# A change to a kernel

A Trainium2 kernel in Tile for eight cores. Each change is traced through the code before it is run; then its result is given, and at the end why.

## The inputs

From the reference program:

~~~python
kernel_name = 'mk_macaron_d1_jaxref_r4_d8c627'
~~~

The reference program's inputs, by name, type and shape, before any split over the cores:

~~~text
L0_attn_resid: bfloat16 [4, 1024, 512]
L0_attn_norm_w: bfloat16 [512]
L0_attn_W_skip: bfloat16 [512, 1024]
L0_attn_W_in: bfloat16 [512, 1024]
L0_attn_conv_w: bfloat16 [4, 1, 1024]
L0_attn_conv_b: bfloat16 [1024]
L0_attn_W_delta_1: bfloat16 [1024, 128]
L0_attn_W_delta_2: bfloat16 [128, 1024]
L0_attn_b_delta_2: bfloat16 [1024]
L0_attn_W_B: bfloat16 [1024, 16]
L0_attn_W_C: bfloat16 [1024, 16]
L0_attn_A_log: bfloat16 [1024, 16]
L0_attn_W_D: bfloat16 [1024]
L0_attn_W_out: bfloat16 [1024, 512]
L0_ffn_W_up: bfloat16 [2048, 512]
L0_ffn_W_gate: bfloat16 [2048, 512]
L0_ffn_W_down: bfloat16 [512, 2048]
~~~

## The kernel

This version passes the check below.

~~~python
import numpy as np
import concourse.bass as bass
from concourse import mybir
bf = mybir.dt.bfloat16
f32 = mybir.dt.float32
A = mybir.AluOpType
AF = mybir.ActivationFunctionType
AX = mybir.AxisListType
RG = [list(range(8))]
mybir_sbuf = bass.MemoryType.SB
AB = ("core_a", "core_b")
ABH = ("core_a", "core_b", "hbm")
CHUNKS = [(0, 256), (256, 256), (512, 256), (768, 256)]
NE = 4
NS = 16
CLAG = 1
LAG = 4
START = 2
TURNS = 2
SLACK = 0.3
QUEUE = 2.0
BIAS = 0.8
HB = 6
NA = 5
AHEAD = 4
def input_shard_spec():
    return {
        "L0_attn_resid": (AB, None, None),
        "L0_attn_W_skip": (None, "hbm"),
        "L0_attn_W_in": (None, "hbm"),
        "L0_attn_conv_w": (None, None, "hbm"),
        "L0_attn_conv_b": ("hbm",),
        "L0_attn_W_delta_1": ("hbm", None),
        "L0_attn_W_delta_2": (None, "hbm"),
        "L0_attn_b_delta_2": ("hbm",),
        "L0_attn_W_B": ("hbm", None),
        "L0_attn_W_C": ("hbm", None),
        "L0_attn_A_log": ("hbm", None),
        "L0_attn_W_D": ("hbm",),
        "L0_attn_W_out": ("hbm", None),
        "L0_ffn_W_up": (ABH, None),
        "L0_ffn_W_gate": (ABH, None),
        "L0_ffn_W_down": (None, ABH),
    }
class Plan:
    def __init__(self):
        self.written, self.read, self.free, self.last = {}, {}, {}, 0.0
        self.slots, self.links = {}, 0.0
    def done_with(self, name, eng=None):
        return max([0.0] + [t for d in (self.written, self.read) for e, t in d.get(name, {}).items() if e is not eng])
    def ready(self, name, eng=None):
        return max([0.0] + [t - (0.07 if e is eng else 0.0) for e, t in self.written.get(name, {}).items()])
    def psum(self, pool, tag, bufs):
        def tile(shape, dtype, name, tag=tag):
            t = pool.tile(shape, dtype, name=name, tag=tag)
            used = self.slots.setdefault(tag, [])
            new = t[:].tensor.name
            if len(used) >= bufs:
                used.sort(key=self.done_with)
                self.free[new] = self.done_with(used.pop(0))
            used.append(new)
            return t
        return tile
TABLE = {AF.Exp: 0, AF.Tanh: 0, AF.Softplus: 1}
class Planned:
    def __init__(self, plan, eng, cost):
        self.plan, self.eng, self.cost, self.t, self.table = plan, eng, cost, 0.0, 0
    def __getattr__(self, name):
        f = getattr(self.eng, name)
        def issue(*args, **kw):
            plan = self.plan
            aps = [a for a in (*args, *kw.values()) if isinstance(a, bass.AP)]
            dst = kw["out"] if "out" in kw else args[0]
            srcs = [a for a in aps if a is not dst]
            cols = 1
            for d in dst.shape[1:]:
                cols *= d
            new = dst.tensor.name
            begin = max([self.t, plan.free.get(new, 0.0), plan.done_with(new, self)] + [plan.ready(a.tensor.name, self) for a in srcs])
            end = begin + self.cost(name, cols, dst, srcs)
            if name == "activation" and args[2] in TABLE and TABLE[args[2]] != self.table:
                self.table = TABLE[args[2]]
                end += 1.28
            self.t = end
            plan.written.setdefault(new, {})[self] = end + 0.17
            for a in srcs:
                plan.read.setdefault(a.tensor.name, {})[self] = end + 0.1
            plan.last = max(plan.last, end + 0.17)
            return f(*args, **kw)
        return issue
def vector_cost(name, cols, dst, srcs):
    if name == "tensor_tensor_scan":
        return 0.05 + 0.00208 * cols
    fast = all(a.space == mybir_sbuf and a.dtype == bf for a in (dst, *srcs) if a.shape[-1] > 1)
    if fast and name in ("tensor_tensor", "tensor_copy", "tensor_scalar"):
        return 0.06 + (0.00052 if name == "tensor_tensor" else 0.0004 if name == "tensor_scalar" else 0.00026) * cols
    if name == "tensor_reduce" and cols == 1:
        return 1.13
    if name == "bn_stats":
        return 0.6
    return 0.06 + 0.00105 * cols
def scalar_cost(name, cols, dst, srcs):
    return (0.06 if name == "copy" else 0.18) + 0.00082 * cols
def gpsimd_cost(name, cols, dst, srcs):
    return 0.15 + 0.00195 * cols
def tensor_cost(name, cols, dst, srcs):
    return 0.01 + 0.00044 * cols if name == "matmul" else 0.107
def kernel(tc, ins, outs):
    nc = tc.nc
    plan = Plan()
    V, G = Planned(plan, nc.vector, vector_cost), Planned(plan, nc.gpsimd, gpsimd_cost)
    S, P = Planned(plan, nc.scalar, scalar_cost), Planned(plan, nc.tensor, tensor_cost)
    out = outs[0]
    E = mybir.EngineType
    with (
        tc.sbuf_pool(name="const", bufs=1) as cp,
        tc.sbuf_pool(name="work", bufs=2) as wp,
        tc.sbuf_pool(name="hp", bufs=3) as hp,
        tc.psum_pool(name="ps", bufs=4) as ps,
        tc.psum_pool(name="psb", bufs=3) as psb,
        tc.psum_pool(name="psy", bufs=1) as psy,
        tc.manual_schedule(engines={E.PE, E.Activation, E.DVE, E.Pool}),
    ):
        psw = plan.psum(ps, "w", 4)
        psu = plan.psum(psb, "ub", 3)
        psp = plan.psum(psy, "y", 1)
        def arrival(t):
            plan.last = max(plan.last, plan.ready(t[:].tensor.name))
        def warm(until):
            k = int((until - P.t) / 0.44)
            if k > 0:
                spare = psu([128, 512], f32, name="spare", tag="ub")
                for _ in range(k):
                    P.matmul(spare[:], ident[:], ident[:].unsqueeze(1).broadcast_to([128, 4, 128]), start=True, stop=True)
                P.t = until
        def exchange_time(dst, src):
            cols = 1
            for d in src.shape[1:]:
                cols *= d
            G.t = max(G.t, plan.ready(src.tensor.name)) + 0.1
            plan.links = max(plan.links, G.t + 0.5) + 0.0057 * cols
            plan.written.setdefault(dst.tensor.name, {})["links"] = plan.links + 0.65
        def allgather(dst, src):
            exchange_time(dst, src)
            with tc.collective(replica_groups=RG, shared_outs=[dst], sems=1) as cc:
                inc = cc.remote_dma_broadcast_einops(
                    dst, src, remote_sem=cc.sems[0], repeat="R p f -> S p R f")
                cc.wait_inc(cc.sems[0], inc, acquire=[dst])
        ta = wp.tile([128, 8, 512], bf, name="ta", tag="rv", bufs=2)
        tb = wp.tile([128, 8, 512], bf, name="tb", tag="rv", bufs=2)
        tq1 = wp.tile([128, 2048], bf, name="tq1", tag="dB", bufs=4)
        tq2 = wp.tile([128, 2048], bf, name="tq2", tag="dB", bufs=4)
        wu = ta[:, 0:2, :]
        wg = ta[:, 2:4, :]
        wd = ta[:, 4:6, :].rearrange("p a (b e) -> p (a b) e", e=256)
        junk = ta[:, 6:8, :].rearrange("p a d -> p (a d)")
        nc.sync.dma_start(out=wu, in_=ins["L0_ffn_W_up"].rearrange("(a p) d -> p a d", p=128))
        nc.scalar.dma_start(out=wg, in_=ins["L0_ffn_W_gate"].rearrange("(a p) d -> p a d", p=128))
        nc.sync.dma_start(out=wd, in_=ins["L0_ffn_W_down"].rearrange("(a p) e -> p a e", p=128))
        alog = cp.tile([128, 4, 16], bf, name="alog")
        cbm = cp.tile([128, 512], bf, name="cbm")
        G.memset(cbm[:], 0.0)
        vrow = wp.tile([8, 512], bf, name="vrow", tag="yg", bufs=2)
        def small_loads():
            nc.sync.dma_start(out=vrow[0:4, :], in_=ins["L0_attn_conv_w"].rearrange("k o e -> k (o e)"))
            nc.sync.dma_start(out=vrow[4:5, :], in_=ins["L0_attn_conv_b"][:].unsqueeze(0))
            nc.sync.dma_start(out=vrow[5:6, :], in_=ins["L0_attn_b_delta_2"][:].unsqueeze(0))
            nc.sync.dma_start(out=vrow[6:7, :], in_=ins["L0_attn_W_D"][:].unsqueeze(0))
            nc.sync.dma_start(out=vrow[7:8, :], in_=ins["L0_attn_norm_w"][:].unsqueeze(0))
            nc.sync.dma_start(out=cbm[0:1, :], in_=ins["L0_attn_conv_b"][:].unsqueeze(0))
            nc.sync.dma_start(out=alog[:], in_=ins["L0_attn_A_log"].rearrange("(a p) e -> p a e", p=128))
        par_sp = nc.sync.partition_id() % 2
        xs = []
        resid = ins["L0_attn_resid"]
        for c, (st, L) in enumerate(CHUNKS):
            T = L // 2
            xc = cp.tile([128, 512], bf, name=f"x{c}")
            nc.sync.dma_start(
                out=xc[0:T, :], in_=resid[0, st:st + L, :].rearrange("(j t) d -> j t d", j=2)[bass.ds(par_sp, 1), :, :].rearrange("j t d -> (j t) d"))
            xs.append(xc)
            if c == 1:
                small_loads()
        pb_v = (nc.vector.partition_id() // 2) * 2
        mate_v = pb_v + (nc.vector.partition_id() + 1) % 2
        mine_pe = nc.tensor.partition_id() % 2
        other_pe = (nc.tensor.partition_id() + 1) % 2
        ident = cp.tile([128, 128], bf, name="ident")
        idn = nc.inline_tensor(np.eye(128, dtype=np.float32))
        nc.gpsimd.dma_start(out=ident[:], in_=idn[:])
        ones = cp.tile([128, 128], f32, name="ones")
        G.memset(ones[:], 1.0)
        negh = cp.tile([128, 2], f32, name="negh")
        G.memset(negh[:], -0.5)
        onesb = cp.tile([128, 1], bf, name="onesb")
        bcp = cp.tile([128, 2, 128], bf, name="bcp")
        abuf = [cp.tile([128, 512], f32, name=f"a{i}") for i in range(NA)]
        G.memset(onesb[:], 1.0)
        G.memset(bcp[:], 0.0)
        for at in abuf:
            G.memset(at[:], 0.0)
        for t, at in [(ta, 2.7), (ident, 4.7)] + [(x, 4.4 + 0.4 * i) for i, x in enumerate(xs)]:
            plan.written[t[:].tensor.name] = {"load": at}
        G.t, S.t = 2.0, 4.3
        stats = cp.tile([128, 3], f32, name="stats")
        V.tensor_reduce(out=stats[:, 0:1], in_=wu.rearrange("p a d -> p (a d)"), op=A.add, axis=AX.X, apply_absolute_value=True)
        S.activation(junk, wg.rearrange("p a d -> p (a d)"), AF.Abs, accum_out=stats[:, 1:2])
        V.tensor_reduce(out=stats[:, 2:3], in_=wd.rearrange("p a d -> p (a d)"), op=A.add, axis=AX.X, apply_absolute_value=True)
        stall = cp.tile([128, 8, 3], f32, name="stall")
        allgather(stall[:], stats[:])
        win = cp.tile([128, 4, 512], bf, name="win")
        w1 = cp.tile([128, 4, 128], bf, name="w1")
        wbc = cp.tile([128, 4, 32], bf, name="wbc")
        def early_loads():
            nc.scalar.dma_start(out=win[:], in_=ins["L0_attn_W_in"].rearrange("(a p) e -> p a e", p=128))
            nc.scalar.dma_start(out=w1[:], in_=ins["L0_attn_W_delta_1"].rearrange("(a p) e -> p a e", p=128))
        raws = []
        for iw, (w, na, nb) in enumerate(((wu, 2, 4), (wg, 2, 4), (wd, 4, 2))):
            pt = psw([128, 1024], bf, name="pt", tag="w")
            for b_ in range(nb):
                for a_ in range(na):
                    k_ = b_ * na + a_ if iw == 2 else a_ * nb + b_
                    P.transpose(pt[:, k_ * 128:(k_ + 1) * 128], w[:, a_, b_ * 128:(b_ + 1) * 128], ident[:])
            raw = tb[:, iw * 2:iw * 2 + 2, :].rearrange("p a d -> p (a d)")
            S.copy(raw, pt[:])
            raws.append(raw)
            if iw == 1:
                early_loads()
        tot = cp.tile([128, 3], f32, name="tot")
        scl = cp.tile([128, 3], f32, name="scl")
        thr = cp.tile([128, 3], f32, name="thr")
        nthr = cp.tile([128, 3], f32, name="nthr")
        fs = cp.tile([128, 1], f32, name="fs")
        def scales():
            pst = psw([128, 24], f32, name="pst", tag="w")
            P.matmul(pst[:], ones[:], stall[:].rearrange("p r k -> p (r k)"), start=True, stop=True)
            V.tensor_reduce(out=tot[:], in_=pst[:].rearrange("p (r k) -> p k r", k=3), op=A.add, axis=AX.X)
            V.tensor_scalar(out=scl[:], in0=tot[:], scalar1=1.0 / (2048 * 512), scalar2=1e-8, op0=A.mult, op1=A.add)
            V.tensor_scalar(out=thr[:], in0=scl[:], scalar1=0.5, scalar2=None, op0=A.mult)
            V.tensor_scalar(out=nthr[:], in0=scl[:], scalar1=-0.5, scalar2=None, op0=A.mult)
        def folded_scales():
            V.tensor_scalar(out=fs[:], in0=scl[:, 0:1], scalar1=scl[:, 1:2], scalar2=0.25, op0=A.mult, op1=A.mult)
            V.tensor_scalar(out=fs[:], in0=fs[:], scalar1=scl[:, 2:3], scalar2=None, op0=A.mult)
            V.tensor_scalar(out=sgu[:], in0=scl[:, 0:1], scalar1=0.5, scalar2=None, op0=A.mult)
        sgu = cp.tile([128, 1], f32, name="sgu")
        q1 = tq1[:]
        q2 = tq2[:, 0:1024]
        wq1 = [[cp.tile([128, 8, 512], bf, name=f"wq1{a_}{k}") for k in range(2)] for a_ in range(2)]
        wq2 = [cp.tile([128, 8, 512], bf, name=f"wq2{a_}") for a_ in range(2)]
        def quant(dst, src, tmp, k):
            V.tensor_scalar(out=tmp, in0=src, scalar1=nthr[:, k:k + 1], scalar2=None, op0=A.is_lt)
            V.scalar_tensor_tensor(out=dst, in0=src, scalar=thr[:, k:k + 1], in1=tmp, op0=A.is_gt, op1=A.subtract)
        def quantized_weights(then):
            dsts = [wq1[a_][k] for a_ in range(2) for k in range(2)] + wq2
            with tc.collective(replica_groups=RG, shared_outs=[d[:] for d in dsts], sems=6) as cc:
                incs = []
                for i, d in enumerate(dsts):
                    if i == 2:
                        then()
                    if i < 4:
                        a_, k = i // 2, i % 2
                        src = q1[:, i * 512:(i + 1) * 512]
                        quant(src, raws[k][:, a_ * 512:(a_ + 1) * 512], (junk, tq2[:, 1024:2048])[k][:, a_ * 512:(a_ + 1) * 512], k)
                    else:
                        a_ = i - 4
                        src = q2[:, a_ * 512:(a_ + 1) * 512]
                        quant(src, raws[2][:, a_ * 512:(a_ + 1) * 512], tb[:, 6 + a_, :], 2)
                    exchange_time(d[:], src)
                    incs.append(cc.remote_dma_broadcast_einops(d[:], src, remote_sem=cc.sems[i], repeat="R p f -> S p R f"))
                for sem, inc, d in zip(cc.sems, incs, dsts):
                    cc.wait_inc(sem, inc, acquire=[d[:]])
        vt = cp.tile([128, 4, 8], f32, name="vt")
        wsk = cp.tile([128, 4, 512], bf, name="wsk")
        w2 = cp.tile([128, 512], bf, name="w2")
        wout = cp.tile([128, 4, 512], bf, name="wout")
        A3 = cp.tile([128, 4, 16], f32, name="A3")
        dgw = cp.tile([128, 4, 4, 128], bf, name="dgw")
        dgD = cp.tile([128, 4, 128], bf, name="dgD")
        wD = cp.tile([128, 4], f32, name="wD")
        hst = cp.tile([128, 4, 16], bf, name="hst")
        def columns():
            pv = psw([128, 4, 8], bf, name="pv", tag="w")
            for a_ in range(4):
                P.transpose(pv[:, a_, :], vrow[:, a_ * 128:(a_ + 1) * 128], ident[0:8, 0:8])
            S.copy(vt[:], pv[:])
            S.activation(A3[:], alog[:], AF.Exp)
        def diagonals():
            V.tensor_scalar(out=wD[:], in0=vt[:, :, 6], scalar1=0.5, scalar2=None, op0=A.mult)
            for et in range(NE):
                for k in range(4):
                    V.tensor_scalar(out=dgw[:, et, k, :], in0=ident[:], scalar1=vt[:, et, k:k + 1], scalar2=None, op0=A.mult)
                V.tensor_scalar(out=dgD[:, et, :], in0=ident[:], scalar1=wD[:, et:et + 1], scalar2=None, op0=A.mult)
            V.tensor_scalar(out=A3[:], in0=A3[:], scalar1=-1.0, scalar2=None, op0=A.mult)
        def late_loads():
            nc.scalar.dma_start(out=wbc[:, :, 0:16], in_=ins["L0_attn_W_B"].rearrange("(a p) e -> p a e", p=128))
            nc.scalar.dma_start(out=wbc[:, :, 16:32], in_=ins["L0_attn_W_C"].rearrange("(a p) e -> p a e", p=128))
            nc.scalar.dma_start(out=wsk[:], in_=ins["L0_attn_W_skip"].rearrange("(a p) e -> p a e", p=128))
            nc.scalar.dma_start(out=w2[:], in_=ins["L0_attn_W_delta_2"][:, :])
            nc.scalar.dma_start(out=wout[:], in_=ins["L0_attn_W_out"].rearrange("(a p) e -> p a e", p=128))
        def scale_in():
            for a_ in range(4):
                V.tensor_scalar(out=win[:, a_, :], in0=win[:, a_, :], scalar1=vt[:, a_, 7:8], scalar2=None, op0=A.mult)
            G.tensor_scalar(out=w1[:], in0=w1[:], scalar1=0.5, scalar2=None, op0=A.mult)
            G.tensor_scalar(out=wbc[:, :, 0:16], in0=wbc[:, :, 0:16], scalar1=0.5, scalar2=None, op0=A.mult)
            G.tensor_scalar(out=wbc[:, :, 16:32], in0=wbc[:, :, 16:32], scalar1=0.25, scalar2=None, op0=A.mult)
        def scale_skip():
            for a_ in range(4):
                V.tensor_scalar(out=wsk[:, a_, :], in0=wsk[:, a_, :], scalar1=vt[:, a_, 7:8], scalar2=None, op0=A.mult)
        def stats_of(x, T, both=False):
            bs = wp.tile([128, 6], f32, name="bs", tag="bs")
            V.bn_stats(bs[:T], x)
            mv = wp.tile([128, 8], f32, name="mv", tag="mv")
            V.bn_aggr(mv[:T, 0:2], bs[:T])
            V.tensor_scalar(out=mv[:T, 2:3], in0=mv[:T, 1:2], scalar1=1e-5, scalar2=None, op0=A.add)
            if both:
                V.tensor_scalar(out=mv[:T, 3:4], in0=mv[:T, 1:2], scalar1=1.0 + 1e-5, scalar2=1e-10, op0=A.mult, op1=A.add)
            k = 2 if both else 1
            rs = wp.tile([128, 4], f32, name="rs", tag="rs")
            G.tensor_tensor(out=rs[:T, 0:k], in0=mv[:T, 2:2 + k], in1=negh[:T, 0:k], op=A.pow)
            return mv, rs
        def minus_mean(mv, rs, T):
            G.tensor_scalar(out=rs[:T, 2:3], in0=mv[:T, 0:1], scalar1=rs[:T, 0:1], scalar2=-1.0, op0=A.mult, op1=A.mult)
        def transposed(xn, dst, T):
            pt = psw([128, 4, 128], bf, name="ptx", tag="w")
            for k in range(4):
                P.transpose(pt[:, k, 0:T], xn[:T, k * 128:(k + 1) * 128], ident[0:T, 0:T])
            yield
            S.copy(dst.rearrange("p (k t) -> p k t", k=4), pt[:, :, 0:T])
            yield
        busy = []
        def ffn(x, res, T, spare=False, early=False, quick=False, first=False):
            xn = wp.tile([128, 512], bf, name="xn", tag="xn")
            mv, rs = stats_of(x[:T], T)
            if not quick:
                minus_mean(mv, rs, T)
            yield
            if quick:
                V.tensor_scalar(out=xn[:T], in0=x[:T], scalar1=mv[:T, 0:1], scalar2=rs[:T, 0:1], op0=A.subtract, op1=A.mult)
            else:
                S.activation(xn[:T], x[:T], AF.Identity, scale=rs[:T, 0:1], bias=rs[:T, 2:3])
            yield
            if spare:
                hid = wp.tile([128, 16, 128], bf, name="hid", tag="cr", bufs=2)
            else:
                hid = wp.tile([128, 16, 128], bf, name="hid", tag="hid", bufs=1)
            def needs(t):
                if first:
                    plan.last = 0.01
                arrival(t)
            bank, tag = (psu, "ub") if spare else (psw, "w")
            W, gn = 512, 512 // T
            xT = wp.tile([128, 512], bf, name="xT", tag="xT")
            yield from transposed(xn, xT[:, 0:4 * T], T)
            needs(wq1[0][0])
            while not early and busy:
                yield
            busy.append(1)
            def mm(g, k, pp):
                for i in range(gn):
                    mt = g * gn + i
                    for dk in range(4):
                        P.matmul(pp[:, i * T:(i + 1) * T], wq1[mt // 8][k][:, mt % 8, dk * 128:(dk + 1) * 128], xT[:, dk * T:(dk + 1) * T], start=(dk == 0), stop=(dk == 3))
            def combine(g, th, pu, pg):
                vv = wp.tile([128, 512], bf, name="vv", tag="vv")
                V.scalar_tensor_tensor(out=vv[:, 0:W], in0=th[:, 0:W], scalar=1.0, in1=pu[:, 0:W], op0=A.add, op1=A.mult)
                V.tensor_tensor(out=hid[:, g * gn:(g + 1) * gn, 0:T], in0=vv[:, 0:W].rearrange("p (m t) -> p m t", t=T),
                                in1=pg[:, 0:W].rearrange("p (m t) -> p m t", t=T), op=A.mult)
            prev = None
            for g in range(16 // gn):
                if prev:
                    combine(g - 1, *prev)
                    if early:
                        yield
                if first and g == 0:
                    warm(plan.ready(wq1[0][0][:].tensor.name))
                pu = bank([128, 512], f32, name="pu", tag=tag)
                mm(g, 0, pu)
                needs(wq1[g * gn // 8][1])
                yield
                th = wp.tile([128, 512], bf, name="th", tag="th")
                S.activation(th[:, 0:W], pu[:, 0:W], AF.Tanh, scale=sgu[:])
                pg = bank([128, 512], f32, name="pg", tag=tag)
                mm(g, 1, pg)
                needs(wq2[0] if g + 1 == 16 // gn else wq1[(g + 1) * gn // 8][0])
                yield
                prev = (th, pu, pg)
            combine(16 // gn - 1, *prev)
            pd = bank([128, 512], f32, name="pd", tag=tag)
            for mt in range(16):
                P.matmul(pd[:T], hid[:, mt, 0:T], wq2[mt // 8][:, mt % 8, :], start=(mt == 0), stop=(mt == 15))
                if mt % 4 == 3:
                    if mt == 7:
                        needs(wq2[1])
                    yield
            V.scalar_tensor_tensor(out=res[:T], in0=pd[:T], scalar=fs[:T], in1=x[:T], op0=A.mult, op1=A.add)
            busy.pop()
        state = {}
        def stA(c):
            st, L = CHUNKS[c]
            T = L // 2
            cs = state.setdefault(c, {})
            x1 = wp.tile([128, 512], f32, name="x1", tag="x1", bufs=4)
            yield from ffn(xs[c], x1, T, c == 1, c <= 1, c <= 1, c == 0)
            mv, rs = stats_of(x1[:T], T, both=True)
            minus_mean(mv, rs, T)
            G.tensor_scalar(out=rs[:T, 3:4], in0=rs[:T, 0:1], scalar1=1.0, scalar2=None, op0=A.add)
            yield
            xr = wp.tile([128, 512], bf, name="xr", tag="xn")
            V.tensor_scalar(out=xr[:T], in0=x1[:T], scalar1=mv[:T, 0:1], scalar2=rs[:T, 1:2], op0=A.subtract, op1=A.mult)
            yield
            s1 = wp.tile([128, 512], bf, name="s1", tag="s1", bufs=1)
            yield from transposed(xr, s1[:, 0:4 * T], T)
            rv = wp.tile([128, 8, 4 * T], bf, name="rv", tag="rv", bufs=2)
            allgather(rv[:], s1[:, 0:4 * T])
            S.activation(x1[:T], x1[:T], AF.Identity, scale=rs[:T, 3:4], bias=rs[:T, 2:3])
            cs["xy"] = x1
            arrival(rv)
            yield
            xp = wp.tile([128, 4, L + 4], bf, name="xp", tag="xp")
            if c == 0:
                V.memset(xp[:, :, 0:4], 0.0)
            else:
                Lp = CHUNKS[c - 1][1]
                V.tensor_copy(xp[:, :, 0:4], state[c - 1]["xp"][:, :, Lp:Lp + 4])
            cs["xp"] = xp
            V.tensor_copy(
                xp[:, :, 4:L + 4].rearrange("p k (j t) -> p j k t", j=2),
                rv[:, bass.ds(pb_v, 2), :].rearrange("p j (k t) -> p j k t", k=4))
            yield
        def stB(c):
            st, L = CHUNKS[c]
            cs = state[c]
            NJ = L // 128
            xp = cs["xp"]
            xi = wp.tile([128, 4, L], bf, name="xi", tag="xi")
            sk = wp.tile([128, 4, L], bf, name="sk", tag="sk")
            cs["sk"], cs["xi"] = sk, xi
            def silu2(dst, pp, name):
                fl = pp[:].rearrange("p a l -> p (a l)")
                th = wp.tile([128, 2 * L], bf, name=name, tag="th")
                S.activation(th[:], fl, AF.Tanh, scale=0.5)
                yield
                V.scalar_tensor_tensor(out=dst.rearrange("p a l -> p (a l)"), in0=th[:], scalar=1.0, in1=fl, op0=A.add, op1=A.mult)
            def inproj(et):
                px = psw([128, L + 4], f32, name="px", tag="w")
                for dk in range(4):
                    P.matmul(px[:], win[:, dk, et * 128:(et + 1) * 128], xp[:, dk, :], start=(dk == 0), stop=(dk == 3))
                return px
            def conv(et, pc, xe):
                o = pc[:, et % 2, :]
                P.matmul(o, cbm[:, et * 128:(et + 1) * 128], onesb[:].broadcast_to([128, L]), start=True, stop=False)
                for k in range(4):
                    P.matmul(o, dgw[:, et, k, :], xe[:, k + 1:k + 1 + L], start=False, stop=(k == 3))
            px, pend, pc = inproj(0), None, None
            yield
            for et in range(NE):
                xe = wp.tile([128, L + 4], bf, name="xe", tag="xe")
                S.copy(xe[:], px[:])
                if et + 1 < NE:
                    px = inproj(et + 1)
                yield
                if et % 2 == 0:
                    pc = psw([128, 2, L], f32, name="pc", tag="w")
                conv(et, pc, xe)
                if et % 2 == 1:
                    yield
                    yield from silu2(xi[:, et - 1:et + 1, :], pc, "thc")
            yield
            M = L + 32 * NJ
            s2 = wp.tile([128, M], bf, name="s2", tag="s2")
            p1 = psw([128, M], f32, name="p1", tag="w")
            for et in range(NE):
                P.matmul(p1[:, 0:L], w1[:, et, :], xi[:, et, :], start=(et == 0), stop=(et == 3))
            for j in range(NJ):
                for et in range(NE):
                    P.matmul(p1[:, L + j * 32:L + 32 + j * 32], xi[:, et, j * 128:(j + 1) * 128], wbc[:, et, :], start=(et == 0), stop=(et == 3))
            yield
            S.copy(s2[:], p1[:])
            r2v = wp.tile([128, 8, M], bf, name="r2v", tag="r2v", bufs=1)
            allgather(r2v[:], s2[:])
            def skip(h2):
                pk = psw([128, 2, L], f32, name="pk", tag="w")
                for e2 in range(2):
                    et = h2 * 2 + e2
                    for dk in range(4):
                        P.matmul(pk[:, e2, :], wsk[:, dk, et * 128:(et + 1) * 128], xp[:, dk, 4:], start=(dk == 0), stop=(dk == 3))
                yield
                yield from silu2(sk[:, h2 * 2:h2 * 2 + 2, :], pk, "thk")
            if c > 0:
                yield from skip(0)
                yield from skip(1)
            arrival(r2v)
            yield
            d1 = wp.tile([128, L], bf, name="d1", tag="d1")
            V.tensor_tensor(out=d1[:].unsqueeze(1), in0=r2v[:, bass.ds(pb_v, 1), 0:L], in1=r2v[:, bass.ds(pb_v + 1, 1), 0:L], op=A.add)
            V.tensor_tensor(out=bcp[:, 0:NJ, 0:32].unsqueeze(1), in0=r2v[:, bass.ds(pb_v, 1), L:M].rearrange("p r (j n) -> p r j n", j=NJ),
                            in1=r2v[:, bass.ds(pb_v + 1, 1), L:M].rearrange("p r (j n) -> p r j n", j=NJ), op=A.add)
            yield
            pzs = []
            for h2 in range(2):
                pz = psw([128, 2, L], f32, name="pz", tag="w")
                for e2 in range(2):
                    et = h2 * 2 + e2
                    P.matmul(pz[:, e2, :], w2[:, et * 128:(et + 1) * 128], d1[:], start=True, stop=True)
                pzs.append(pz)
            pct = psw([16, L], bf, name="pct", tag="w")
            for j in range(NJ):
                P.transpose(pct[:, j * 128:(j + 1) * 128], bcp[:, j, 16:32], ident[:])
            dB = [wp.tile([128, 16, 128], bf, name="dB", tag="dB", bufs=4) for _ in range(NJ)]
            cs["dB"] = dB
            def diag_b(j, n):
                if c == 0 and n < 8:
                    for m in range(n, n + 4):
                        V.tensor_scalar(out=dB[j][:, m, :], in0=ident[:], scalar1=bcp[:, j, m:m + 1], scalar2=None, op0=A.mult)
                else:
                    G.tensor_tensor(out=dB[j][:, n:n + 4, :], in0=ident[:].unsqueeze(1).broadcast_to([128, 4, 128]),
                                    in1=bcp[:, j, n:n + 4].unsqueeze(2).broadcast_to([128, 4, 128]), op=A.mult)
            ct = wp.tile([16, L], bf, name="ct", tag="ct", bufs=1)
            cr = wp.tile([128, 16, L], bf, name="cr", tag="cr", bufs=2)
            def spread_c():
                cd = nc.dram_tensor(f"c_rows{c}", [16, L], bf)
                nc.sync.dma_start(out=cd[:, :], in_=ct[:])
                nc.sync.dma_start(out=cr[:], in_=cd[:, :].unsqueeze(0).broadcast_to([128, 16, L]))
                cs["cr"] = cr
            if c == 0:
                V.tensor_copy(ct[:], pct[:])
                spread_c()
                dl = wp.tile([128, 4, L], bf, name="dl", tag="dl")
                u = wp.tile([128, 4, L], bf, name="u", tag="u", bufs=1)
                uT = wp.tile([128, NJ, 512], bf, name="uT", tag="uT")
                pt = psw([128, NJ, 512], bf, name="ptu", tag="w")
                for et in range(NE):
                    S.activation(dl[:, et, :], pzs[et // 2][:, et % 2, :], AF.Softplus, bias=vt[:, et, 5:6])
                cs["dl"] = dl
                for n in (8, 12):
                    for j in range(NJ):
                        diag_b(j, n)
                yield
                for j in range(NJ):
                    diag_b(j, 0)
                def transposed_u(ets):
                    for et in ets:
                        for j in range(NJ):
                            P.transpose(pt[:, j, et * 128:(et + 1) * 128], u[:, et, j * 128:(j + 1) * 128], ident[:])
                V.tensor_tensor(out=u[:, 0, :], in0=dl[:, 0, :], in1=xi[:, 0, :], op=A.mult)
                transposed_u([0])
                for j in range(NJ):
                    diag_b(j, 4)
                V.tensor_copy(uT[:, :, 0:128], pt[:, :, 0:128])
                V.tensor_tensor(out=u[:, 1:4, :], in0=dl[:, 1:4, :], in1=xi[:, 1:4, :], op=A.mult)
                cs["uT"] = uT
                prep(0)
                prep(1)
                transposed_u([1, 2, 3])
                V.tensor_copy(uT[:, :, 128:512], pt[:, :, 128:512])
                cs["uT"] = uT
                cs["ready"] = True
                yield
                yield from skip(0)
                yield from skip(1)
                return
            diag_b(0, 0)
            if NJ > 1:
                diag_b(1, 0)
            yield
            dl = wp.tile([128, 4, L], bf, name="dl", tag="dl")
            diag_b(0, 4)
            if NJ > 1:
                diag_b(1, 4)
            yield
            for et in range(NE):
                S.activation(dl[:, et, :], pzs[et // 2][:, et % 2, :], AF.Softplus, bias=vt[:, et, 5:6])
            cs["dl"] = dl
            S.copy(ct[:], pct[:])
            spread_c()
            yield
            diag_b(0, 8)
            if NJ > 1:
                diag_b(1, 8)
            yield
            u = wp.tile([128, 4, L], bf, name="u", tag="u", bufs=1)
            V.tensor_tensor(out=u[:], in0=dl[:], in1=xi[:], op=A.mult)
            diag_b(0, 12)
            if NJ > 1:
                diag_b(1, 12)
            yield
            uT = wp.tile([128, NJ, 512], bf, name="uT", tag="uT")
            pt = psw([128, NJ, 512], bf, name="ptu", tag="w")
            for j in range(NJ):
                for et in range(NE):
                    P.transpose(pt[:, j, et * 128:(et + 1) * 128], u[:, et, j * 128:(j + 1) * 128], ident[:])
            if c > 0:
                e0 = wp.tile([128, 4, 16], f32, name="e0", tag="e0", bufs=2)
                V.tensor_tensor(out=e0[:], in0=A3[:], in1=dl[:, :, 0:1].broadcast_to([128, 4, 16]), op=A.mult)
                cs["e0"] = e0
            yield
            S.copy(uT[:], pt[:])
            cs["uT"] = uT
            if c > 0:
                S.activation(e0[:], e0[:], AF.Exp)
            cs["ready"] = True
            yield
        NCH = len(CHUNKS)
        items = [(c, et, n0, 512 // L) for c, (st, L) in enumerate(CHUNKS) for et in range(NE) for n0 in range(0, NS, 512 // L)]
        live = {}
        def prep(i):
            c, et, n0, m = items[i]
            L = CHUNKS[c][1]
            cs = state[c]
            if c > 0 and n0 == 0:
                v0 = wp.tile([128, 16], bf, name="v0", tag="v0")
                V.tensor_tensor(out=v0[:], in0=cs["e0"][:, et, :], in1=hst[:, et, :], op=A.mult)
                cs["v0"] = v0
            ub = psu([128, m, L], f32, name="ub", tag="ub")
            NJ = L // 128
            for j in range(NJ):
                P.matmul(ub[:, :, j * 128:(j + 1) * 128], cs["uT"][:, j, et * 128:(et + 1) * 128], cs["dB"][j][:, n0:n0 + m, :],
                         start=True, stop=(j == NJ - 1 > 0 or c == 0))
                if j == 0 and c > 0:
                    P.matmul(ub[:, :, 0:1], ident[:], cs["v0"][:, n0:n0 + m].unsqueeze(2), start=False, stop=True)
            live[i] = ub
        def decay(i):
            c, et, n0, m = items[i]
            L = CHUNKS[c][1]
            at = abuf[i % NA][:].rearrange("p (n l) -> p n l", l=L)
            if et == 0 and n0 < m * NA and c > 0 and CHUNKS[c - 1][1] != L:
                V.memset(at[:, :, 0:1], 0.0)
            for k in range(m):
                S.activation(at[:, k, 1:L], state[c]["dl"][:, et, 1:L], AF.Exp, scale=A3[:, et, n0 + k:n0 + k + 1])
        def accum(i):
            c, et, n0, m = items[i]
            cs = state[c]
            L = CHUNKS[c][1]
            if n0 == 0:
                cs["py"] = psp([128, L], f32, name="py", tag="y")
                P.matmul(cs["py"][:], dgD[:, et, :], cs["xi"][:, et, :], start=True, stop=False)
            hc = live.pop(("hc", i))
            for k in range(m):
                P.matmul(cs["py"][:], ident[:], hc[:, k, :], start=False, stop=(n0 + k == NS - 1))
        def gate(i):
            c, et, n0, m = items[i]
            cs = state[c]
            if n0 + m < NS:
                return
            if et == 0:
                cs["yg"] = wp.tile([128, 4, CHUNKS[c][1]], bf, name="yg", tag="yg", bufs=2)
            V.tensor_tensor(out=cs["yg"][:, et, :], in0=cs["py"][:], in1=cs["sk"][:, et, :], op=A.mult)
            if et == NE - 1:
                cs["gated"] = True
        def scan(i):
            c, et, n0, m = items[i]
            L = CHUNKS[c][1]
            ub = live.pop(i)
            h = hp.tile([128, m, L], bf, name="h", tag="h", bufs=HB)
            V.tensor_tensor_scan(h[:].rearrange("p n l -> p (n l)"), abuf[i % NA][:],
                                 ub[:].rearrange("p n l -> p (n l)"), 0.0, op0=A.mult, op1=A.add)
            live["h", i] = h
        def cmul(i):
            c, et, n0, m = items[i]
            L = CHUNKS[c][1]
            h = live.pop(("h", i))
            if c < NCH - 1:
                S.copy(hst[:, et, n0:n0 + m].unsqueeze(2), h[:, :, L - 1:L])
            hc = hp.tile([128, m, L], bf, name="hc", tag="hc", bufs=7)
            G.tensor_tensor(out=hc[:], in0=h[:], in1=state[c]["cr"][:, n0:n0 + m, :], op=A.mult)
            live["hc", i] = hc
        def post(c):
            st, L = CHUNKS[c]
            cs = state[c]
            while "gated" not in cs:
                yield
            yg = cs["yg"]
            T = L // 2
            po = []
            for half in (other_pe, mine_pe):
                po.append(psw([128, 512], f32, name="po", tag="w"))
                for et in range(NE):
                    P.matmul(po[-1][:T], yg[:, et, bass.ds(half * T, T)], wout[:, et, :], start=(et == 0), stop=(et == 3))
                yield
                if len(po) == 1:
                    s3 = wp.tile([128, 512], bf, name="s3", tag="s3", bufs=1)
                    S.activation(s3[:T], po[0][:T], AF.Copy, scale=0.5)
                    r3 = wp.tile([128, 8, 512], bf, name="r3", tag="rv", bufs=2)
                    allgather(r3[:T], s3[:T])
            x2 = cs["xy"]
            V.scalar_tensor_tensor(out=x2[:T], in0=po[1][:T], scalar=0.5, in1=x2[:T], op0=A.mult, op1=A.add)
            arrival(r3)
            if c == NCH - 1:
                warm(plan.last + 2.5)
            yield
            V.tensor_tensor(out=x2[:T].unsqueeze(1), in0=x2[:T].unsqueeze(1), in1=r3[:T, bass.ds(mate_v, 1), :], op=A.add)
            o = wp.tile([128, 512], bf, name="o", tag="o", bufs=1)
            yield from ffn(x2, o, T, quick=c == NCH - 1)
            r4 = wp.tile([128, 8, 512], bf, name="r4", tag="rv", bufs=2)
            allgather(r4[:T], o[:T])
            for b in range(4):
                nc.sync.dma_start(out=out[b, st:st + L, :].rearrange("(j t) d -> t j d", j=2), in_=r4[:T, 2 * b:2 * b + 2, :])
            yield
        done = object()
        def run(*gs):
            gs = list(gs)
            while gs:
                gs = [g for g in gs if next(g, done) is not done]
        def then(*gs):
            for g in gs:
                yield from g
        class Stream:
            def __init__(self, g):
                self.g, self.ready, self.over = g, 0.0, False
            def step(self):
                plan.last = 0.0
                self.over = next(self.g, done) is done
                self.ready = max(self.ready, plan.last)
                return plan.last > 0.0
        a1 = stA(1)
        sideA = then(a1, *[stA(c) for c in range(2, NCH)])
        sideP = then(*[post(c) for c in range(NCH - 1)])
        n = len(items)
        first = {c: next(i for i in range(n) if items[i][0] == c) for c in range(NCH)}
        first[NCH] = n
        def startup():
            a0 = stA(0)
            next(a0)
            next(a0)
            yield
            scales()
            quantized_weights(lambda: (next(a1), next(a1)))
            folded_scales()
            next(a0)
            next(a0)
            yield
            columns()
            diagonals()
            for _ in range(4):
                next(a0)
                yield
            late_loads()
            next(a0)
            yield
            next(a0)
            yield
            scale_in()
            yield from a0
            scale_skip()
            yield
            yield from stB(0)
        B, F, R = Stream(startup()), Stream(sideA), Stream(sideP)
        pending = list(range(AHEAD))
        B.step()
        B.step()
        while "ready" not in state.get(0, {}):
            if "dl" in state[0]:
                while pending:
                    decay(pending.pop(0))
            if "dl" in state[0] or B.ready <= P.t + BIAS or F.ready + BIAS >= B.ready or not F.step():
                B.step()
        for i in range(n + LAG + 2):
            if i < n:
                c = items[i][0]
                if i == first[c] + START and c + 1 < NCH:
                    while not B.over:
                        B.step()
                    while "xp" not in state[c + 1]:
                        F.step()
                        R.step()
                    B = Stream(stB(c + 1))
                if i == first[c + 1] - AHEAD and c + 1 < NCH:
                    while "ready" not in state[c + 1]:
                        B.step()
                if i + 2 < n:
                    prep(i + 2)
                if i + AHEAD < n:
                    decay(i + AHEAD)
                scan(i)
            k = i - CLAG
            if 0 <= k < n:
                cmul(k)
            k = i - LAG - 1
            if 0 <= k < n:
                gate(k)
            k = i - LAG
            if 0 <= k < n:
                accum(k)
            for _ in range(TURNS):
                for stream in (B, F, R):
                    if not stream.over and stream.ready <= V.t + SLACK and (stream is B or P.t <= V.t + QUEUE):
                        stream.step()
        run(sideA, sideP, post(NCH - 1))
~~~

## The check

Each version is built for the chip and then run in the instruction-level simulator with its race detector on. The run must end, and the outputs must be finite and agree with the reference within bounds. A version can fail by a data race, a semaphore race, a deadlock, NaN or inf, wrong values, a read of memory that it has not written, or a refusal by the build. The simulator fills memory that was never written with NaN and refuses most reads of bytes that still belong to an earlier tile. Tile gives a tile its slot at its first write; tiles of one tag take their slots in the order in which the code first writes them, while other ready work may be reordered; a deadlock over slots is found when the kernel is built. The race detector takes semaphore waits and drains, with what follows from them, as order. Queue order serves between TensorE's matmuls and transposes, except in the row-tile case below; on another engine it does not order a compute instruction's write after an earlier compute instruction's read, whatever the distance. It also counts as data races, when nothing orders them, two engines on one PSUM bank and 32-partition quadrant, reads included; two matmuls from different row tiles of one tiling mode into one bank and quadrant; and two Pool instructions in which different Q7 cores both read or both write the same 16 partitions, the cores being counted from each operand's start partition. A wait on an engine's compute instruction covers its earlier compute instructions. Most reads of SBUF or PSUM bytes last written under another tensor's name are refused, padding included.

## Change 1, to the kernel above

~~~diff
--- before.py
+++ after.py
@@ -47,6 +47,8 @@
         self.written, self.read, self.free, self.last = {}, {}, {}, 0.0
         self.slots, self.links = {}, 0.0
     def done_with(self, name, eng=None):
+        if name.startswith("dB"):
+            return 0.0
         return max([0.0] + [t for d in (self.written, self.read) for e, t in d.get(name, {}).items() if e is not eng])
     def ready(self, name, eng=None):
         return max([0.0] + [t - (0.07 if e is eng else 0.0) for e, t in self.written.get(name, {}).items()])
@@ -327,7 +329,7 @@
             S.copy(dst.rearrange("p (k t) -> p k t", k=4), pt[:, :, 0:T])
             yield
         busy = []
-        def ffn(x, res, T, spare=False, early=False, quick=False, first=False):
+        def ffn(x, res, T, spare=False, early=False, quick=False, first=False, halves=1, store=None):
             xn = wp.tile([128, 512], bf, name="xn", tag="xn")
             mv, rs = stats_of(x[:T], T)
             if not quick:
@@ -359,6 +361,11 @@
                     mt = g * gn + i
                     for dk in range(4):
                         P.matmul(pp[:, i * T:(i + 1) * T], wq1[mt // 8][k][:, mt % 8, dk * 128:(dk + 1) * 128], xT[:, dk * T:(dk + 1) * T], start=(dk == 0), stop=(dk == 3))
+            relay = not early and not quick
+            def relayed(prev):
+                gg = wp.tile([128, 512], bf, name="gg", tag="gg", bufs=2)
+                S.copy(gg[:, 0:W], prev[2][:, 0:W])
+                prev[2] = gg
             def combine(g, th, pu, pg):
                 vv = wp.tile([128, 512], bf, name="vv", tag="vv")
                 V.scalar_tensor_tensor(out=vv[:, 0:W], in0=th[:, 0:W], scalar=1.0, in1=pu[:, 0:W], op0=A.add, op1=A.mult)
@@ -366,7 +373,7 @@
                                 in1=pg[:, 0:W].rearrange("p (m t) -> p m t", t=T), op=A.mult)
             prev = None
             for g in range(16 // gn):
-                if prev:
+                if prev and not relay:
                     combine(g - 1, *prev)
                     if early:
                         yield
@@ -376,22 +383,35 @@
                 mm(g, 0, pu)
                 needs(wq1[g * gn // 8][1])
                 yield
+                if prev and relay:
+                    relayed(prev)
                 th = wp.tile([128, 512], bf, name="th", tag="th")
                 S.activation(th[:, 0:W], pu[:, 0:W], AF.Tanh, scale=sgu[:])
+                if prev and relay:
+                    combine(g - 1, *prev)
                 pg = bank([128, 512], f32, name="pg", tag=tag)
                 mm(g, 1, pg)
                 needs(wq2[0] if g + 1 == 16 // gn else wq1[(g + 1) * gn // 8][0])
                 yield
-                prev = (th, pu, pg)
+                prev = [th, pu, pg]
+            if relay:
+                relayed(prev)
+                yield
             combine(16 // gn - 1, *prev)
             pd = bank([128, 512], f32, name="pd", tag=tag)
-            for mt in range(16):
-                P.matmul(pd[:T], hid[:, mt, 0:T], wq2[mt // 8][:, mt % 8, :], start=(mt == 0), stop=(mt == 15))
-                if mt % 4 == 3:
-                    if mt == 7:
-                        needs(wq2[1])
-                    yield
-            V.scalar_tensor_tensor(out=res[:T], in0=pd[:T], scalar=fs[:T], in1=x[:T], op0=A.mult, op1=A.add)
+            for half in range(halves):
+                cols = slice(half * 512 // halves, (half + 1) * 512 // halves)
+                for mt in range(16):
+                    P.matmul(pd[:T, cols], hid[:, mt, 0:T], wq2[mt // 8][:, mt % 8, cols], start=(mt == 0), stop=(mt == 15))
+                    if mt % 4 == 3:
+                        if mt == 7:
+                            needs(wq2[1])
+                        yield
+                V.scalar_tensor_tensor(out=res[:T, cols], in0=pd[:T, cols], scalar=fs[:T], in1=x[:T, cols], op0=A.mult, op1=A.add)
+                if store:
+                    store(cols)
+                    if half + 1 < halves:
+                        pd = bank([128, 512], f32, name="pd", tag=tag)
             busy.pop()
         state = {}
         def stA(c):
@@ -522,8 +542,6 @@
                 nc.sync.dma_start(out=cr[:], in_=cd[:, :].unsqueeze(0).broadcast_to([128, 16, L]))
                 cs["cr"] = cr
             if c == 0:
-                V.tensor_copy(ct[:], pct[:])
-                spread_c()
                 dl = wp.tile([128, 4, L], bf, name="dl", tag="dl")
                 u = wp.tile([128, 4, L], bf, name="u", tag="u", bufs=1)
                 uT = wp.tile([128, NJ, 512], bf, name="uT", tag="uT")
@@ -531,47 +549,48 @@
                 for et in range(NE):
                     S.activation(dl[:, et, :], pzs[et // 2][:, et % 2, :], AF.Softplus, bias=vt[:, et, 5:6])
                 cs["dl"] = dl
+                for j in range(NJ):
+                    diag_b(j, 0)
+                V.tensor_copy(ct[:], pct[:])
+                spread_c()
                 for n in (8, 12):
                     for j in range(NJ):
                         diag_b(j, n)
-                yield
-                for j in range(NJ):
-                    diag_b(j, 0)
                 def transposed_u(ets):
                     for et in ets:
                         for j in range(NJ):
                             P.transpose(pt[:, j, et * 128:(et + 1) * 128], u[:, et, j * 128:(j + 1) * 128], ident[:])
                 V.tensor_tensor(out=u[:, 0, :], in0=dl[:, 0, :], in1=xi[:, 0, :], op=A.mult)
                 transposed_u([0])
-                for j in range(NJ):
-                    diag_b(j, 4)
+                diag_b(0, 4)
                 V.tensor_copy(uT[:, :, 0:128], pt[:, :, 0:128])
                 V.tensor_tensor(out=u[:, 1:4, :], in0=dl[:, 1:4, :], in1=xi[:, 1:4, :], op=A.mult)
+                for j in range(1, NJ):
+                    diag_b(j, 4)
                 cs["uT"] = uT
                 prep(0)
                 prep(1)
                 transposed_u([1, 2, 3])
+                cs["ready"] = True
+                yield
                 V.tensor_copy(uT[:, :, 128:512], pt[:, :, 128:512])
-                cs["uT"] = uT
-                cs["ready"] = True
                 yield
                 yield from skip(0)
                 yield from skip(1)
                 return
-            diag_b(0, 0)
-            if NJ > 1:
-                diag_b(1, 0)
-            yield
             dl = wp.tile([128, 4, L], bf, name="dl", tag="dl")
-            diag_b(0, 4)
-            if NJ > 1:
-                diag_b(1, 4)
-            yield
             for et in range(NE):
                 S.activation(dl[:, et, :], pzs[et // 2][:, et % 2, :], AF.Softplus, bias=vt[:, et, 5:6])
             cs["dl"] = dl
             S.copy(ct[:], pct[:])
             spread_c()
+            diag_b(0, 0)
+            if NJ > 1:
+                diag_b(1, 0)
+            yield
+            diag_b(0, 4)
+            if NJ > 1:
+                diag_b(1, 4)
             yield
             diag_b(0, 8)
             if NJ > 1:
@@ -661,7 +680,7 @@
             if c < NCH - 1:
                 S.copy(hst[:, et, n0:n0 + m].unsqueeze(2), h[:, :, L - 1:L])
             hc = hp.tile([128, m, L], bf, name="hc", tag="hc", bufs=7)
-            G.tensor_tensor(out=hc[:], in0=h[:], in1=state[c]["cr"][:, n0:n0 + m, :], op=A.mult)
+            (V if i >= len(items) - 2 else G).tensor_tensor(out=hc[:], in0=h[:], in1=state[c]["cr"][:, n0:n0 + m, :], op=A.mult)
             live["hc", i] = hc
         def post(c):
             st, L = CHUNKS[c]
@@ -689,11 +708,14 @@
             yield
             V.tensor_tensor(out=x2[:T].unsqueeze(1), in0=x2[:T].unsqueeze(1), in1=r3[:T, bass.ds(mate_v, 1), :], op=A.add)
             o = wp.tile([128, 512], bf, name="o", tag="o", bufs=1)
-            yield from ffn(x2, o, T, quick=c == NCH - 1)
-            r4 = wp.tile([128, 8, 512], bf, name="r4", tag="rv", bufs=2)
-            allgather(r4[:T], o[:T])
-            for b in range(4):
-                nc.sync.dma_start(out=out[b, st:st + L, :].rearrange("(j t) d -> t j d", j=2), in_=r4[:T, 2 * b:2 * b + 2, :])
+            def store(cols):
+                w = cols.stop - cols.start
+                r4 = wp.tile([128, 8, w], bf, name="r4", tag="rv", bufs=2)
+                allgather(r4[:T], o[:T, cols])
+                for b in range(4):
+                    (nc.sync, nc.scalar)[b % 2 if c == NCH - 1 else 0].dma_start(
+                        out=out[b, st:st + L, cols].rearrange("(j t) d -> t j d", j=2), in_=r4[:T, 2 * b:2 * b + 2, :])
+            yield from ffn(x2, o, T, quick=c == NCH - 1, halves=2 if c == NCH - 1 else 1, store=store)
             yield
         done = object()
         def run(*gs):
@@ -744,15 +766,13 @@
             yield
             yield from stB(0)
         B, F, R = Stream(startup()), Stream(sideA), Stream(sideP)
-        pending = list(range(AHEAD))
         B.step()
         B.step()
         while "ready" not in state.get(0, {}):
-            if "dl" in state[0]:
-                while pending:
-                    decay(pending.pop(0))
-            if "dl" in state[0] or B.ready <= P.t + BIAS or F.ready + BIAS >= B.ready or not F.step():
+            if "xp" in state[1] or B.ready <= P.t + BIAS or F.ready + BIAS >= B.ready or not F.step():
                 B.step()
+        for i in range(AHEAD):
+            decay(i)
         for i in range(n + LAG + 2):
             if i < n:
                 c = items[i][0]
~~~

### Trace

1. Hunks in order.
   - `done_with` returns 0.0 for names starting "dB" (planner only).
   - `ffn` gains `halves`, `store`, `relay` and a new tag "gg" (bufs 2). `combine(g-1)` moves after the next `pu` and Tanh. `pd` is split by columns.
   - `stB` c==0: the order of `diag_b`, `ct` and `spread_c` changes, and `ready` is set before the second `uT` copy.
   - `stB` c>0: Softplus, the `ct` copy and `spread_c` move ahead of every `diag_b`, and the yields between go.
   - `cmul`: the last two items run on Vector.
   - `post`: `store(cols)` holds `r4`, the gather and the output DMAs, on two queues for the last chunk.
   - Startup loop: the first four decays move after it, and its test becomes `"xp" in state[1]`.

2. Planner. `done_with` feeds `begin` and the sort of PSUM slots. It emits no wait, so it can only alter issue order.

3. Space for gg: 512 bf16 = 1024 B, two slots, 2048 B per partition. The pools are already large, so they are added up, small tiles rounded to 32 B.
   - const: `wq1` 32768, `wq2` 16384, `abuf` 10240, `x0..x3` 4096, `win`, `wsk`, `wout`, `dgw` 4096 each, and about 13.1 KB of small tiles: about 86560.
   - work: rv 16384, dB 16384, cr 16384, x1 8192, r2v 5120, yg 4096, hid 4096, xp 4160, xi, sk, dl, uT 4096 each, xn, xT, vv, th, gg, u 2048 each, the rest about 7.7 KB: about 111232.
   - hp: 6·1024 + 7·1024 = 13312.
   - Total about 211104. The Trainium skill's SBUF page leaves about 208 KiB = 212992, so about 1.9 KB remains. It fits, narrowly. `r4` at w=256 is smaller than its slot.

4. Relay values. `S.copy(gg[:, 0:W], prev[2][:, 0:W])` reads `pg`, then `prev[2] = gg`; `prev` is now a list, so the assignment is legal. For g=0 `prev` is None. For g=1 the order is: `pu1` matmuls, yield, copy of `pg0`, Tanh of `pu1`, `combine(0)` with th0, pu0, gg. After g=3, `relayed(prev)`, yield, `combine(3)`. All four groups of `hid` are written once before `pd` reads them. `gg` is written whole, since W=512.

5. Does "th" (bufs 2) jam? At the Tanh of g+1, th(g) and perhaps a silu tile are live. `combine(g)` needs `gg` (copied earlier on ScalarE), th(g) and pu(g), all produced earlier, so Vector frees th(g) and Tanh proceeds.

6. Tag "w" (4 slots). Across its first yield a relaying `ffn` now holds pu(g-1), pg(g-1) and pu(g): three, where it held one. `stB` can hold `px` and `pc`, five in all. Does a cycle form?
   - With px1 live, `pc` waits; the next ScalarE item, `S.copy(xe[:], px[:])`, frees px1, so `pc` starts.
   - px2 then waits for the ffn's next step, whose `S.copy` of `pg` frees a bank.
   - A cycle forms if `stB` reaches the Tanh of `pc` on ScalarE before that ffn step. The turn loop steps B, F, R in rotation, gated by `stream.ready`. PE work issued earlier in the ffn gives it an earlier `ready` than the conv behind it, so the ffn normally steps first. B goes first inside a turn, so a narrow window remains that depends on planned times. This is not closed outright.

7. The c>0 group pz0, pz1, pct, with three banks held elsewhere: pz0 takes the fourth. Softplus for et 0 and 1 frees it, pz1 follows, Softplus for et 2 and 3 frees that, and pct is copied by `S.copy(ct[:], pct[:])`. All are issued in one step, so the removed yields make this place safer than before.

8. c==0 and unwritten bytes. `prep(0)` and `prep(1)` read `uT` columns 0:128 and dB rows 0..3, written by the first copy and `diag_b(j, 0)`. `prep(2)` at i=0 needs rows 4,5: `diag_b(0, 4)` and the loop `range(1, NJ)` precede `ready`. Rows 8..15 come from the earlier loop over (8, 12). `uT` 128:512 is copied one step after `ready`. Is it before item 8 (et=1), prepared at i=6? At i=2 `while not B.over: B.step()` finishes the stream, so that copy is issued first.

9. `state[1]` in the loop test: the second `B.step()` runs `quantized_weights`, whose `then` calls `next(a1)`, and `stA` does `state.setdefault(c, {})`. The key exists. When "xp" appears only B steps, and B sets `ready` before ending. `decay(0..3)` read `dl`, written by then, and precede `scan(0)`.

10. `pd` halves. For the last chunk, half 0 writes columns 0:256 of one bank; after `store`, `pd = bank(...)` gives half 1 another tile. So `start=True` on half 1 neither clears bits under half 0 nor writes its bank while Vector reads it. Other calls use `halves=1`, the old form. With `store=None` in `stA` nothing is called.

11. `store`. For the last chunk `o[:T, 0:256]` is sent while Vector later writes 256:512: disjoint bytes. Each `r4` is [128, 8, 256] in tag "rv"; r3's only reader, the `x2` add, was issued earlier, so both slots come free. The scalar queue holds two output DMAs per half, and the remaining PE and Vector work does not need ScalarE, since quick `ffn` has no later Activation. All four b and both column halves are stored.

12. Vector `cmul`: `h`, `cr` and `hc` are SBUF bf16 tiles starting at partition 0, legal, and in one quadrant as the Trainium skill's Vector page wants. Tile supplies the wait on the scan.

13. Weighing. Data coverage, order and space close. The riskiest new access is `pu(g)` in tag "w" while the previous pair is unread, closed in the usual order by `relayed(prev)`, which frees `pg` ahead of anything that needs `pu(g)`. The remaining risk is a slot deadlock through stepping order, possible rather than certain. The forecast is a pass.

Verdict before the run: it passes the check (chance of passing: 66 in 100).

### Result

The version passed the check.

## Why change 1 passed

A near version deadlocked:

~~~text
concourse.bass_interp.DeadlockException: Deadlock detected!
Tile pg_3125 (needed by I-3126, InstMatmult from kernel.py::91) is waiting for a slot of tag 'w' of pool 'ps' (bufs=4); all of that tag's slots are held by pct_3114, pu_3078, pz_3108, pz_3111.
If the tiles on a line above must be live at the same time, raise bufs= for their tag or give some of them another tag.
Core 0, ins I-3127, InstMatmult from kernel.py::91 deadlocked waiting for instruction I-3126, InstMatmult from kernel.py::91 to start in instruction I-3127
Core 0, ins I-3128, InstMatmult from kernel.py::91 deadlocked waiting for instruction I-3127, InstMatmult from kernel.py::91 to start in instruction I-3128
[cut]
~~~

From that version to this one:

~~~diff
--- before.py
+++ after.py
@@ -550,4 +550,6 @@
                     S.activation(dl[:, et, :], pzs[et // 2][:, et % 2, :], AF.Softplus, bias=vt[:, et, 5:6])
                 cs["dl"] = dl
+                for j in range(NJ):
+                    diag_b(j, 0)
                 V.tensor_copy(ct[:], pct[:])
                 spread_c()
@@ -577,13 +579,5 @@
                 yield from skip(1)
                 return
-            diag_b(0, 0)
-            if NJ > 1:
-                diag_b(1, 0)
-            yield
             dl = wp.tile([128, 4, L], bf, name="dl", tag="dl")
-            diag_b(0, 4)
-            if NJ > 1:
-                diag_b(1, 4)
-            yield
             for et in range(NE):
                 S.activation(dl[:, et, :], pzs[et // 2][:, et % 2, :], AF.Softplus, bias=vt[:, et, 5:6])
@@ -591,4 +585,11 @@
             S.copy(ct[:], pct[:])
             spread_c()
+            diag_b(0, 0)
+            if NJ > 1:
+                diag_b(1, 0)
+            yield
+            diag_b(0, 4)
+            if NJ > 1:
+                diag_b(1, 4)
             yield
             diag_b(0, 8)
@@ -766,13 +767,11 @@
             yield from stB(0)
         B, F, R = Stream(startup()), Stream(sideA), Stream(sideP)
-        pending = list(range(AHEAD))
         B.step()
         B.step()
         while "ready" not in state.get(0, {}):
-            if "dl" in state[0]:
-                while pending:
-                    decay(pending.pop(0))
             if "xp" in state[1] or B.ready <= P.t + BIAS or F.ready + BIAS >= B.ready or not F.step():
                 B.step()
+        for i in range(AHEAD):
+            decay(i)
         for i in range(n + LAG + 2):
             if i < n:
~~~

The tight place is tag "w" with four slots. For c>0, `stB` fills three of them with pz, pz and pct, beside a relaying `ffn` that holds at least one. This version issues Softplus, which reads both pz tiles, and `S.copy(ct[:], pct[:])` in the same step as their matmuls, ahead of the first `diag_b`, so no `ffn` step can queue work before the readers that free the banks.

The near version put `diag_b(0, 0)`, `yield`, `diag_b(0, 4)`, `yield` between the two. Its message shows the result: `pg_3125` waits while pct_3114, pu_3078, pz_3108 and pz_3111 hold every slot. The `pg` matmul then blocks TensorE's later work. ScalarE work issued in those yields that needs it, such as the `gg` copy of `pg` or an `hst` copy behind a stalled scan, must stand ahead of Softplus, since the pz matmuls precede `pg_3125` on TensorE and both pz tiles are still held; the cut message does not show which.

The deciding rule, from the message and the code: a tile waits until a slot of its tag is free, and under `manual_schedule` the readers that free it must not stand behind that wait. The passing kernel before the change has the same yields without the relay copy; its issue order evidently kept the four from locking. Which order did so is not shown.

On a chip. No chip run of this version is shown, and a pass in the simulator leaves that open.

The trace in hindsight. The forecast was right. Step 7 decided it: "All are issued in one step" is the line the near run bears out, though step 13 ranked `pu(g)` as the riskiest access instead. Step 3 has one false figure, "about 13.1 KB of small tiles": the listed const tiles sum to 79872, so the small ones are 6688 bytes for the stated 86560; the total 211104 recounts correctly. Step 2's "it can only alter issue order" is too narrow: `warm` also turns planned times into a count of matmuls. The doubt left open in step 6 is settled by this pass for this order alone. No step rested on left-out lines; step 6's "normally steps first" was a guess about planned times.

To carry over. When streams share a PSUM tag under a manual schedule, check each yield between a tile's matmul and the reader that frees its slot, and count what other streams can allocate or queue there.
